# A change to a kernel

A Trainium2 kernel in raw Bass. Each change is traced through the code before it is run; then its result is given, and at the end why.

## The inputs

From the reference program:

~~~python
kernel_name = 'mk_xattn_ffn_d2_seqx_r4_28ab5e'
~~~

The reference program's inputs, by name, type and shape:

~~~text
x: float32 [4, 512, 256]
ctx_1024: float32 [4, 512, 256]
L0_xattn_Wq: float32 [256, 256]
L0_xattn_bq: float32 [256]
L0_xattn_Wk: float32 [256, 256]
L0_xattn_bk: float32 [256]
L0_xattn_Wv: float32 [256, 256]
L0_xattn_bv: float32 [256]
L0_xattn_Er: float32 [512, 16]
L0_ffn_ln1_w: float32 [256]
L0_ffn_ln1_b: float32 [256]
L0_ffn_ln2_w: float32 [256]
L0_ffn_ln2_b: float32 [256]
L0_ffn_Wqkv: float32 [256, 768]
L0_ffn_bqkv: float32 [768]
L0_ffn_Wo: float32 [256, 256]
L0_ffn_bo: float32 [256]
L0_ffn_gate_W: float32 [256, 8]
L0_ffn_fc1_w: float32 [8, 1024, 256]
L0_ffn_fc1_b: float32 [8, 1024]
L0_ffn_fc2_w: float32 [8, 256, 1024]
L0_ffn_fc2_b: float32 [8, 256]
L1_xattn_Wq: float32 [256, 16, 64]
L1_xattn_bq: float32 [16, 64]
L1_xattn_Wk: float32 [256, 16, 64]
L1_xattn_bk: float32 [16, 64]
L1_xattn_Wv: float32 [256, 16, 64]
L1_xattn_bv: float32 [16, 64]
L1_xattn_Wo: float32 [16, 64, 256]
L1_xattn_bo: float32 [256]
L1_ffn_router_w: float32 [16, 256]
L1_ffn_router_b: float32 [16]
L1_ffn_expert_w: float32 [16, 256, 256]
~~~

## The kernel

This version passes the check below. Parts that the changes do not touch are left out, as marked.

~~~python
from contextlib import ExitStack
import concourse.bass as bass
from concourse import mybir
ALU = mybir.AluOpType
ACT = mybir.ActivationFunctionType
AX = mybir.AxisListType
F32 = mybir.dt.float32
F32R = mybir.dt.float32r
BF16 = mybir.dt.bfloat16
I32 = mybir.dt.int32
P = 128
D = 256
DK = D // P
B, S = 4, 512
T = B * S
TB = T // P
# ... lines 17 to 21 left out
E0, F0 = 8, 1024
FK = F0 // P
# ... lines 24 to 28 left out
TOP0, TOP1 = 2, 6
# ... lines 30 to 32 left out
NT0 = TOP0 * T // P + E0
NTAB = TB + E0 * E0 + NT0 + E0
# ... lines 35 to 94 left out
def build(nc, A, out):
    with ExitStack() as ctx:
# ... lines 97 to 104 left out
        def place(name, shape, dt, o=None):
            n = 1
            for s in shape[1:]:
                n *= s
            nbytes = n * (2 if dt == BF16 else 4)
            return nc.alloc_sbuf_tensor_at(name, shape, dt, offset=region(nbytes) if o is None else o)
        KB = 1024
# ... lines 112 to 117 left out
        rPT = region(28 * KB)
        rPb = region(8 * KB)
        rW0 = region(6 * KB)
        rWF = region(8 * KB)
        rQS = region(8 * KB)
        rnrm = region(4 * KB)
        nrm = place("nrm", [P, 4, D], F32, rnrm)
        VE = place("VE", [P, TB, H0, VW0], F32, rVE)
        Hs = place("Hs", [P, TB, D], F32, rR1)
        ON = place("ON", [P, TB, D], F32, rR1 + 16 * KB)
        EN = [place(f"EN{r}", [P, HQ, P * r + P], F32, rQB + KB * r * (r + 1)) for r in range(RT)]
        OSa = [place(f"OSa{i}", [P, S], F32, rQB + 20 * KB + 2 * KB * i) for i in range(2)]
        QPa = [place(f"QPa{i}", [P, S], F32, rQB + 24 * KB + 2 * KB * i) for i in range(3)]
        CTA = place("CTA", [P, DK, T], F32, rKT)
        SR = [place(f"SR{r}", [P, HQ, P * r + P], F32, rR1 + KB * r * (r + 1)) for r in range(RT)]
        SN = [place(f"SN{i}", [P, S], F32, rR1 + 20 * KB + 2 * KB * i) for i in range(6)]
        PTa = [[place(f"PTa{i}_{r}", [P, HQ, P * r + P], F32, rPT + 20 * KB * i + KB * r * (r + 1)) for r in range(RT)]
               for i in range(2)]
        WAq = place("WAq", [P, DK, D], F32, rWF)
        WAk = place("WAk", [P, DK, D], F32, rWF + 2 * KB)
        WAv = place("WAv", [P, DK, D], F32, rQS)
        Ka = [place(f"Ka{i}", [P, S], F32, o) for i, o in enumerate((rQS + 2 * KB, rQS + 4 * KB, rWF + 6 * KB))]
        ErP = [place("ErP0", [P, S], F32, rQS + 6 * KB), place("ErP1", [P, S], F32, rWF + 4 * KB)]
        tmpA = [place(f"tmpA{i}", [P, RT, HQ * DH0], F32, rnrm + KB * i) for i in range(2)]
        bpad = place("bpad", [P, 2, 16], F32)
        hmask = place("hmask", [P, 2], F32)
        bq0s = place("bq0s", [P, 2], F32)
        WFs = place("WFs", [P, DK, 2 * D], F32, rWF)
        WFv = place("WFv", [P, DK, D], F32, rQS)
        WO = place("WO", [P, DK, D], F32, rQS + 2 * KB)
        KP = place("KP", [P, HGS, T], F32, rQB)
        QP = [place(f"QP{i}", [P, S], F32, rKT + 2 * KB * i if i < 3 else rQS + 4 * KB) for i in range(4)]
        MX = [place(f"MX{i}", [P, RT, P], F32, rKT + 6 * KB + 2 * KB * i) for i in range(2)]
        OS = [place(f"OS{i}", [P, S], F32, rKT + 10 * KB + 2 * KB * i) for i in range(2)]
        maskw = place("maskw", [P, S], F32, rKT + 14 * KB)
        PTf = [[place(f"PTf{i}_{c}", [P, HQ, S - c * P], F32, rPT + 20 * KB * i + KB * c * (9 - c)) for c in range(RT)]
               for i in range(2)]
        dump = [place(f"dump{i}", [P, S], F32, rnrm + 2 * KB * i) for i in range(2)]
        EW = place("EW", [P, E0, (DK * F0 + FK * D)], F32, rQB)
        assert rPT + 16 * KB >= rQB + E0 * 16 * KB
        NM = place("NM", [P, TB, D], F32, rPT + 16 * KB)
        zero = place("zero", [P, 4, D], F32, rWF + 4 * KB)
# ... lines 160 to 167 stand in the diff
        rconst = place("rconst", [P, 2 * P], F32, rWF)
        rtab = place("rtab", [P, NTAB], F32, rWF + KB)
        pick = place("pick", [P, NT0, E0], F32, rWF + 2 * KB)
        prod = place("prod", [P, NT0, E0], F32, rWF + 4 * KB)
        msk = place("msk", [P, TB + 1, E0], F32, rPT + 34 * KB)
        rk = place("rk", [P, TB + 1, E0], F32, rPT + 35 * KB)
        small = [place(f"small{i}", [P, E0], F32) for i in range(4)]
        pos_f = [place(f"pos_f{i}", [P, TB], F32) for i in range(2)]
        pos = [place(f"pos{i}", [P, TB], I32) for i in range(2)]
        gpair = [place(f"gpair{i}", [P, TB], F32) for i in range(2)]
        te_f = place("te_f", [P, NT0], F32)
        te = place("te", [P, NT0], I32)
        YP = [place("YP0", [P, TB, D], F32, rQB + 16 * KB), place("YP1", [P, TB, D], F32, rPT)]
        W1 = place("W1", [P, 3, DK, H1 * DH1], F32, rR1)
        WO1 = place("WO1", [P, 8, D], F32, rR1 + 24 * KB)
        CT1 = place("CT1", [P, DK, T], F32, rKT)
        PT1 = [place(f"PTb{i}", [P, 2, RT, S], F32, rQB + 16 * KB * i) for i in range(2)]
        O1T = [place("O1T0", [P, HP, S], F32, rVE), place("O1T1", [P, HP, S], F32, rPT)]
        K1 = [place(f"K1_{i}", [P, S], F32, rPT + 16 * KB + 2 * KB * i) for i in range(2)]
        Q1 = [place(f"Q1_{i}", [P, S], F32, rPT + 20 * KB + 2 * KB * i) for i in range(2)]
        V1 = [place(f"V1_{i}", [P, RT, P], F32, rPT + 24 * KB + 2 * KB * i) for i in range(2)]
        P1 = [place(f"P1_{i}", [P, 2, S], F32, (rPb if i < 2 else rWF) + 4 * KB * (i % 2)) for i in range(4)]
        nm1 = place("nm1", [P, 4, 2], F32)
        sm1 = place("sm1", [P, 4, 2], F32)
        rc1 = place("rc1", [P, 4, 2], F32)
        rows1 = place("rows1", [P, H1 * DH1 + D], F32, rW0)
        WE = place("WE", [P, DK, E1, D], F32, rQB)
        NThi = place("NThi", [P, DK, T], F32R, rR1)
        NTlo = place("NTlo", [P, DK, T], F32R, rR1 + 16 * KB)
        WEhi = [place(f"WEhi{i}", [P, DK, 2 * D], F32R, rPT + 4 * KB * i) for i in range(2)]
        WElo = [place(f"WElo{i}", [P, DK, 2 * D], F32R, rPT + 8 * KB + 4 * KB * i) for i in range(2)]
        RW = place("RW", [P, DK, E1], F32)
        GW = place("GW", [P, DK, E0], F32)
        fc2b = place("fc2b", [E0, D], F32)
        rb_row = place("rb_row", [P, E1], F32)
        idf = place("idf", [P, P], F32)
# ... lines 204 to 220 left out
        PD = [ctx.enter_context(nc.psum_tensor(f"PS{i}", [P, 2, 512], F32)) for i in range(4)]
        PS = [PD[i // 2][:, i % 2, :] for i in range(8)]
        G = PS[6:8]
        SB, TRA = PS[2:5], PS[5:7]
        TR1, OUT1, GB = PS[4:6], PS[6], PS[7]
        NAT, MB = PS[4:7], PS[7]
        HQ8 = P // HQ
        xs = nc.dram_tensor("pair_tokens", (NT0 * P, D), F32, kind="Internal").ap()
        ys = nc.dram_tensor("pair_outputs", (NT0 * P, D), F32, kind="Internal").ap()
        rel = [[nc.dram_tensor(f"rel{i}_{r}", (P, HQ * (P * r + P)), F32, kind="Internal").ap() for r in range(RT)]
               for i in range(3)]
        ld = {k: sem("ld_" + k) for k in
              ("ctx0", "w0", "const", "x", "er", "wf", "wvo", "rows0", "late", "route", "ew", "w1", "x0", "x1", "wk0", "wv0", "ctx1", "rows1", "we0", "we")}
# ... lines 234 to 255 left out
        def wrote(ins, name, j):
            ins.then_inc(g_full[slot(name, j)[0]], 1)
# ... lines 258 to 261 left out
        def has_read(ins, name, j):
            ins.then_inc(g_free[slot(name, j)[0]], 1)
# ... lines 264 to 277 left out
        a_pl = sem("a_rel_masked")
        a_s = sem("a_scores")
        a_tt = sem("a_negmax")
        a_ex = sem("a_exp")
        a_tr = sem("a_transposed")
        a_pt = {"act": sem("a_pt_act"), "dve": sem("a_pt_dve")}
        a_pv = sem("a_pv")
        a_rc = sem("a_recip")
        a_mw = sem("a_bank_written")
        a_mr = sem("a_bank_read")
        a_x = sem("a_added")
        c_nat = sem("c_scores")
        c_max = sem("c_negmax")
        c_ex = sem("c_exp")
        c_rc = sem("c_recip")
        c_nm = sem("c_normalised")
        c_tr = sem("c_transposed")
        c_pta = sem("c_pt_head0")
        c_ptd = sem("c_pt_head1")
        c_pv = sem("c_pv")
        c_ot = sem("c_out_copied")
        c_gw = sem("c_bank_written")
        c_gr = sem("c_bank_read")
        f_nat = sem("f_scores")
        f_max = sem("f_max")
        f_st = sem("f_scores_transposed")
        f_ex = sem("f_exp")
        f_ca = sem("f_causal")
        f_pv = sem("f_pv")
        f_rc = sem("f_recip")
        f_mw = sem("f_bank_written")
        f_mr = sem("f_bank_read")
        f_mz = sem("f_max_zeroed")
        s_hb = sem("hs_plus_bias")
        s_xh = sem("x_plus_hs")
        s_xb = sem("x_plus_bo1")
        s_gate = sem("gates")
# ... lines 315 to 322 stand in the diff
        s_zero = sem("zero")
        s_xz = sem("pair_tokens_zeroed")
        s_xs = sem("pair_tokens")
        s_xin = [sem(f"moe0_xin{i}") for i in range(2)]
        s_yst = [sem(f"moe0_stored{i}") for i in range(2)]
        s_yp = [sem(f"pair_outputs{i}") for i in range(4)]
        s_rt = {k: sem("router_" + k) for k in ("mask", "in0", "exp0", "in1", "exp1")}
        s_y1 = sem("moe1_y")
        s_m1 = sem("moe1_acc")
        s_lo = sem("moe1_tokens_split")
        s_wh = sem("moe1_weights_high")
        s_ws = sem("moe1_weights_split")
        SUMS = [(0, 0)]
        for tb in range(1, TB):
            SUMS += [(tb, 0), (tb - 1, 1)]
        SUMS += [(TB - 1, 1)]
        block = ctx.enter_context(nc.Block())
        @block.sync
        def _(sp):
            tokens = A["x"].rearrange("(t p) d -> p t d", p=P)
            sp.dma_start(X[:, 0:RT], tokens[:, 0:RT]).then_inc(ld["x0"], 16)
            sp.dma_start(idf[:], A["ident"]).then_inc(ld["const"], 16)
            sp.dma_start(cols[:], A["cols"]).then_inc(ld["const"], 16)
            sp.dma_start(WAq[:], A["wq0T"].rearrange("(k p) n -> p k n", p=P)).then_inc(ld["w0"], 16)
            sp.wait_ge(s_erz, 2)
            for j in range(HQ):
                for e in range(2):
                    o = HQ8 * j + DH0 * e
                    sp.dma_start(ErP[e][o:o + DH0, :], A["ErT"]).then_inc(ld["er"], 16)
            sp.dma_start(WAk[:], A["wk0T"].rearrange("(k p) n -> p k n", p=P)).then_inc(ld["wk0"], 16)
            sp.dma_start(CTA[:], A["ctxT"].rearrange("(k p) t -> p k t", p=P)).then_inc(ld["ctx0"], 16)
            sp.dma_start(X[:, RT:], tokens[:, RT:]).then_inc(ld["x1"], 16)
            sp.dma_start(WAv[:], A["wv0T"].rearrange("(k p) n -> p k n", p=P)).then_inc(ld["wv0"], 16)
            for i, r in enumerate(("bv0", "bvf", "bof")):
                sp.dma_start(rows0[:, i], A[r].partition_broadcast(P)).then_inc(ld["rows0"], 16)
            def rel_write(n, r):
                if n < 2:
# ... lines 360 to 367 left out
            def rel_read(n, r):
# ... lines 369 to 372 left out
                skewed = bass.AP(rel[n % 3][r].tensor, P - 1, [[w - 1, P], [1, w]])
# ... lines 374 to 391 left out
            def expert_weights(e):
                sp.dma_start(EW[:, e, 0:DK * F0].rearrange("p (k f) -> p k f", k=DK),
                             A["fc1T"][e].rearrange("(k p) f -> p k f", p=P)).then_inc(ld["ew"], 16)
                sp.dma_start(EW[:, e, DK * F0:].rearrange("p (k d) -> p k d", k=FK),
                             A["fc2T"][e].rearrange("(k p) d -> p k d", p=P)).then_inc(ld["ew"], 16)
# ... lines 397 to 401 left out
            for i in range(NT0 // 4):
# ... lines 403 to 421 left out
            def load_tokens(j, s):
                sp.dma_start(xin[s][:], xs[bass.ds(j * P, P), :]).then_inc(s_xin[s], 16)
            def store_outputs(j, s):
                sp.wait_ge(s_e["ys"], j + 1)
                sp.dma_start(ys[bass.ds(j * P, P), :], ysb[s][:]).then_inc(s_yst[s], 16)
            def moe0_tile(j, s, first=False, last=False):
                if not last:
                    sp.wait_ge(s_e["xt"], j + 1)
                    load_tokens(j + 2, s)
                if not first:
                    store_outputs(j - 1, 1 - s)
            sp.wait_ge(s_xs, 16 * TOP0 * TB)
            load_tokens(0, 0)
            load_tokens(1, 1)
            moe0_tile(0, 0, first=True)
            moe0_tile(1, 1)
            with sp.Fori(1, NT0 // 2 - 1) as jp:
                for s in range(2):
                    moe0_tile(2 * jp + s, s)
            moe0_tile(NT0 - 2, 0, last=True)
            moe0_tile(NT0 - 1, 1, last=True)
            store_outputs(NT0 - 1, 1)
# ... lines 444 to 446 left out
            sp.wait_ge(s_yst[0], 16 * (NT0 // 2))
            sp.wait_ge(s_yst[1], 16 * (NT0 // 2))
# ... lines 449 to 462 left out
        def _(pool):
# ... lines 464 to 505 left out
            pool.wait_ge(s_xz, 16 * (NT0 // 4))
            pool.wait_ge(s_e["idx"], 2)
            for tb in range(TB):
                for i in range(TOP0):
                    pool.indirect_dma_start(xs, bass.IndirectOffsetOnAxis(pos[i][:, tb:tb + 1], 0), NM[:, tb, :],
                                            None).then_inc(s_xs, 16)
            for s in range(2):
                pool.wait_ge(s_yst[s], 16 * (NT0 // 2))
            for tb in range(TB):
                for i in range(TOP0):
                    pool.indirect_dma_start(YP[i][:, tb, :], None, ys,
                                            bass.IndirectOffsetOnAxis(pos[i][:, tb:tb + 1], 0))\
# ... lines 518 to 528 left out
        def _(pe):
            mm = nc.tensor.matmul
            def project(bank, w, src, n, m=P):
                for k in range(DK):
                    last = mm(bank[0:m, 0:n], w(k), src(k), start=(k == 0), stop=(k == DK - 1))
                return last
            def ln_transposes(t, name, src):
                for tb in range(TB):
                    bank = bank_for_write(pe, name, tb)
                    pe.wait_ge(ln_sem[t]["nrm"], tb + 1)
                    for k in range(DK):
                        last = nc.tensor.transpose(bank[:, k * P:k * P + P], src(tb)[:, k * P:k * P + P], idf[:])
# ... lines 541 to 548 left out
            def tokens_a(i):
                bank_a(("l", i))
                pe.wait_ge(ln_sem[0]["nrm"], 2 * i + 2)
                for k in range(DK):
                    for x in range(2):
                        last = nc.tensor.transpose(MB[:, (2 * k + x) * P:(2 * k + x + 1) * P],
                                                   nrm[:, (2 * i + x) % 4, k * P:k * P + P], idf[:])
                last.then_inc(a_mw, 1)
            def rel_scores_a(n, r):
# ... lines 558 to 563 left out
                for pr in range(2):
                    for i in range(2):
                        o = HQ8 * (2 * pr + i)
                        last = mm(PD[(2 * q + pr) % 3][:, i, 0:w], QPa[0][o:o + HQ8, r * P:r * P + P], ErP[n][o:o + HQ8, S - w:S],
# ... lines 568 to 580 left out
            def scores_a(n, u):
# ... lines 582 to 594 left out
                for i in range(2):
                    if e < NJ:
                        o = HQ8 * (2 * (1 - pr) + i)
                        rel_mm = mm(PD[0][:, i, 0:w], QPa[e // 2 % 3][o:o + HQ8, r * P:r * P + P], ErP[e % 2][o:o + HQ8, S - w:S],
                                    start=True, stop=True)
                    if n >= 0:
                        o = HQ8 * (2 * pr + i)
                        key_mm = mm(SB[(ku + i) % 3][:, 0:w], QPa[n // 2 % 3][o:o + HQ8, r * P:r * P + P],
# ... lines 603 to 607 left out
            def transposes_a(t):
# ... lines 609 to 611 left out
                for i in range(A_UPTO[t - 1] if t else 0, A_UPTO[t]):
# ... lines 613 to 615 left out
                    for x, j in enumerate(A_GROUPS[i][1]):
                        for c in range(r + 1):
                            o = (x * (r + 1) + c) * P
                            last = nc.tensor.transpose(TRA[i % 2][:, o:o + P], SN[(2 * t + j) % 6][:, c * P:c * P + P], idf[:])
                    last.then_inc(a_tr, 1)
            def values_a(n, r):
# ... lines 622 to 626 left out
                for c in range(r + 1):
                    for j in range(HQ):
                        last = mm(MB[HQ8 * j:HQ8 * j + VW0, r * P:r * P + P], VE[:, b * RT + c, head_of(g, j), :],
                                  PTa[n % 2][r][:, j, c * P:c * P + P], start=(c == 0), stop=(c == r), skip_group_check=True)
                last.then_inc(a_pv, 1)
            def out_to_tokens_a(n):
                bank_a(("o", n))
                for r in range(RT):
                    last = nc.tensor.transpose(MB[:, r * P:r * P + P], OSa[n % 2][:, r * P:r * P + P], idf[:])
# ... lines 636 to 692 left out
            def scores_f(s):
# ... lines 694 to 708 left out
                for x in range(2):
                    if s >= 0:
                        b, hg = divmod(n, HGS)
                        o = HQ8 * (2 * pr + x)
                        keys_mm = mm(PD[s % 2][:, x, 0:S - c * P], KP[o:o + HQ8, hg, b * S + c * P:b * S + c * P + P],
                                     QP[n % 4][o:o + HQ8, c * P:S], start=True, stop=True)
                    if m < NJ:
                        b, hg = divmod(m, HGS)
                        o, r = HQ8 * (2 * (1 - pr) + x), F_ROWS[i]
                        rows_mm = mm(NAT[(2 * g + x) % 3][:, 0:w], QP[m % 4][o:o + HQ8, r * P:r * P + P],
# ... lines 719 to 723 left out
            def values_f(n):
                bank_f(("p", n))
                b, hg = divmod(n, HGS)
                for c in range(RT):
                    pe.wait_ge(f_ca, n * RT + c + 1)
                    for j in range(HQ):
                        last = mm(MB[HQ8 * j:HQ8 * j + VW0, c * P:S], VE[:, b * RT + c, head_of(hg, j), :],
                                  PTf[n % 2][c][:, j, :], start=(c == 0), stop=(c == RT - 1), skip_group_check=True)
# ... lines 732 to 736 left out
            def max_to_rows(n):
                bank_f(("mx", n))
                pe.wait_ge(f_max, n * NSU + NSU)
                for r in range(RT):
                    last = nc.tensor.transpose(MB[:, r * P:r * P + P], MX[n % 2][:, r, :], idf[:])
                last.then_inc(f_mw, 1)
            def out_to_tokens(n):
                bank_f(("ot", n))
                for r in range(RT):
                    last = nc.tensor.transpose(MB[:, r * P:r * P + P], OS[n % 2][:, r * P:r * P + P], idf[:])
# ... lines 747 to 765 left out
            for tb in range(TB):
                bank = bank_for_write(pe, "ont", tb)
                pe.wait_ge(f_mr, M_AT["ot", NJ - 1] + 1)
                for k in range(DK):
                    last = nc.tensor.transpose(bank[:, k * P:k * P + P], ON[:, tb, k * P:k * P + P], idf[:])
                wrote(last, "ont", tb)
            for tb in range(TB):
                bank = bank_for_write(pe, "wo", tb)
                wait_stored(pe, "ont", tb)
                wrote(project(bank, lambda k: NT[:, k, tb * P:tb * P + P], lambda k: WO[:, k, :], D), "wo", tb)
            ln_transposes(2, "ln2", lambda tb: NM[:, tb])
            pe.wait_ge(ld["late"], 80)
            wait_all_stored(pe, "ln2")
            bank = bank_for_write(pe, "rt0", 0)
            for tb in range(TB):
                for k in range(DK):
                    last = mm(bank[:, tb * E0:tb * E0 + E0], NT[:, k, tb * P:tb * P + P], GW[:, k, :],
                              start=(k == 0), stop=(k == DK - 1), skip_group_check=True)
            wrote(last, "rt0", 0)
            pe.wait_ge(ld["route"], 32)
            pe.wait_ge(s_rt["mask"], 1)
            bank = bank_for_write(pe, "rank", 0)
            mm(bank[:, 0:(TB + 1) * E0], rconst[:, 0:P], msk[:].rearrange("p t e -> p (t e)"), start=True, stop=False,
               skip_group_check=True)
            for tb in range(TB):
                last = mm(bank[:, (tb + 1) * E0:(TB + 1) * E0].rearrange("p (t e) -> p t e", e=E0),
                          rconst[:, P:], msk[:, tb:tb + 1, :].to_broadcast([P, TB - tb, E0]),
                          start=False, stop=(tb == TB - 1), skip_group_check=True)
            wrote(last, "rank", 0)
            pe.wait_ge(s_gate, 1)
            for i in range(4):
                bank = bank_for_write(pe, "gt", i)
                for q in range(4):
                    last = nc.tensor.transpose(bank[0:E0, q * P:q * P + P], gat[:, i * 4 + q, 0:E0], idf[:])
                wrote(last, "gt", i)
            wait_all_stored(pe, "gt")
            for tb in range(TB):
                if tb >= 4:
                    pe.wait_ge(s_e["x"], tb - 3)
                mm(PS[2 + tb % 4][:, 0:D], gT[:, tb, :], fc2b[:], start=True, stop=True).then_inc(s_e["y"], 1)
            def tokens(s, count):
                pe.wait_ge(s_xin[s], count)
                for k in range(DK):
                    last = nc.tensor.transpose(PS[0][:, k * P:k * P + P], xin[s][:, k * P:k * P + P], idf[:])
# ... lines 810 to 845 stand in the diff
            tokens(0, 16)
            moe0_tile(0, 0, 16, first=True)
            moe0_tile(1, 1, 32)
            with pe.Fori(1, NT0 // 2 - 1) as jp:
                for s in range(2):
                    moe0_tile(2 * jp + s, s, 16 * jp + 16 + 16 * s)
            moe0_tile(NT0 - 2, 0, 16 * (NT0 // 2))
# ... lines 853 to 859 stand in the diff
            pe.wait_ge(ld["ctx1"], 16)
            def bank1(use):
                if G_AT[use]:
                    pe.wait_ge(c_gr, G_AT[use])
                return GB
            def keys_c(m):
                b, p = divmod(m, HP)
                project(bank1(("k", m)), lambda k: W1[:, 1, k, p * P:p * P + P], lambda k: CT1[:, k, b * S:b * S + S], S)\
                    .then_inc(c_gw, 1)
            def queries_c(m):
                b, p = divmod(m, HP)
                project(bank1(("q", m)), lambda k: W1[:, 0, k, p * P:p * P + P], lambda k: NT[:, k, b * S:b * S + S], S)\
                    .then_inc(c_gw, 1)
            def values_to_bank(m):
                b, p = divmod(m, HP)
                bank = bank1(("v", m))
                for c in range(RT):
                    for k in range(DK):
                        last = mm(bank[:, c * P:c * P + P], CT1[:, k, b * S + c * P:b * S + c * P + P],
                                  W1[:, 2, k, p * P:p * P + P], start=(k == 0), stop=(k == DK - 1), skip_group_check=True)
                last.then_inc(c_gw, 1)
            def project_out(i):
                b, q = divmod(i, RT)
                pe.wait_ge(c_ot, HP * (b + 1))
                bank = bank1(("o", i))
                for p in range(HP):
                    last = mm(bank[:, 0:D], O1T[b % 2][:, p, q * P:q * P + P], WO1[:, p, :], start=(p == 0),
                              stop=(p == HP - 1))
                last.then_inc(c_gw, 1)
            def scores_c(s):
                m, r = divmod(s, RT)
                if r == 0:
                    pe.wait_ge(c_gr, G_AT["q", m] + 1)
                if s >= 2:
                    pe.wait_ge(c_ex, s - 1)
                for j in range(2):
                    o = DH1 * j
                    last = mm(PD[s % 2][:, j, :], Q1[m % 2][o:o + DH1, r * P:r * P + P], K1[m % 2][o:o + DH1, :],
                              start=True, stop=True)
                last.then_inc(c_nat, 1)
            def transposes_c(s):
                pe.wait_ge(c_nm, s + 1)
                for j in range(2):
                    if s:
                        pe.wait_ge(c_ptd if j else c_pta, s)
                    for c in range(RT):
                        last = nc.tensor.transpose(TR1[j][:, c * P:c * P + P], P1[s % 4][:, j, c * P:c * P + P], idf[:])
                    last.then_inc(c_tr, 1)
            def values_c(i):
# ... lines 909 to 915 left out
                for j in range(2):
                    o = DH1 * j
                    last = mm(OUT1[o:o + DH1, :], V1[m % 2][:, c, o:o + DH1], PT1[m % 2][:, j, c, :], start=(c == 0),
                              stop=(c == RT - 1), skip_group_check=True)
# ... lines 920 to 945 left out
            for tb in range(TB):
                for k in range(DK):
                    last = mm(bank[:, tb * E1:tb * E1 + E1], NT[:, k, tb * P:tb * P + P], RW[:, k, :],
                              start=(k == 0), stop=(k == DK - 1), skip_group_check=True)
            wrote(last, "rt1", 0)
            with pe.Fori(0, E1 // 4) as eq:
                for i in range(2):
                    pe.wait_ge(s_ws, eq * 2 + i + 1)
                    for tb in range(TB):
# ... lines 955 to 959 left out
                        for n, (x, w) in enumerate(parts):
                            for k in range(DK):
                                last = mm(PS[tb % 8][:], x[:, k, t], w[i][:, k, :], start=(n + k == 0),
# ... lines 963 to 965 left out
        def _(act):
            af = nc.scalar.activation
            def ln_part(t, name, w=None, bcol=None, transposed=True, split=False):
                act.wait_ge(ln_sem[t]["var"], 1)
                af(sd[:], mv[:, :, 1], ACT.Sqrt, bias=eps_c[:, 0:1]).then_inc(ln_sem[t]["sd"], 1)
                for tb in range(TB if transposed else 0):
                    bank = bank_for_read(act, name, tb)
                    if split:
                        af(NThi[:, :, tb * P:tb * P + P], bank[:, 0:D].rearrange("p (k q) -> p k q", k=DK), ACT.Copy)
                    for k in range(DK):
                        if w is None:
                            last = af(NT[:, k, tb * P:tb * P + P], bank[:, k * P:k * P + P], ACT.Identity)
                        else:
                            last = af(NT[:, k, tb * P:tb * P + P], bank[:, k * P:k * P + P], ACT.Identity,
# ... lines 980 to 982 left out
            def sqrt_a(i, tb0, tb1):
                act.wait_ge(ln_sem[0]["var"], i + 1)
                af(sd[:, tb0:tb1], mv[:, tb0:tb1, 1], ACT.Sqrt, bias=eps_c[:, 0:1]).then_inc(ln_sem[0]["sd"], 1)
            def tokens_a(i):
                act.wait_ge(a_mw, A_W["l", i] + 1)
                af(NT[:, :, 2 * i * P:2 * (i + 1) * P], MB[:].rearrange("p (k t) -> p k t", k=DK), ACT.Copy).then_inc(a_mr, 1)
            def rel_copy_first(n, r):
# ... lines 990 to 992 left out
                af(to[:, 0:2, :], PD[2 * q % 3][:, :, 0:w], ACT.Copy).then_inc(a_en, 1)
            def queries_a(m):
                act.wait_ge(a_mw, A_W["q", m] + 1)
                af(QPa[m % 3][:], MB[:], ACT.Identity, scale=DH0 ** -0.5, bias=bq0s[:, m % 2:m % 2 + 1])\
                    .then_inc(a_mr, 1)
            def keys_a(m):
                act.wait_ge(a_mw, A_W["k", m] + 1)
                for e in range(2):
                    last = af(Ka[(2 * m + e) % 3][:], MB[:], ACT.Identity, scale=hmask[:, e:e + 1],
                              bias=bpad[:, e, 2 + m % 2:3 + m % 2])
                last.then_inc(a_mr, 1)
            def rel_copy(n, u):
# ... lines 1005 to 1010 left out
                af(EN[r][:, h:h + 2, :], PD[0][:, :, 0:P * r + P], ACT.Copy).then_inc(a_en, 1)
            def exp_a(n, u):
                w, ku = P * (u // 2) + P, n * NSU + 2 * u
                for i in range(2):
                    act.wait_ge(a_tt, ku + i + 1)
                    sn = SN[(ku + i) % 6][:, 0:w]
                    af(sn, sn, ACT.Exp, bias=nm[:, (ku + i) % 16:(ku + i) % 16 + 1], scale=-1.0).then_inc(a_ex, 1)
            def weights_a(t):
                n, u = divmod(t, NUA)
                r, pr = divmod(u, 2)
                for i in range(A_UPTO[t - 1] if t else 0, A_UPTO[t]):
                    _, js, who, _ = A_GROUPS[i]
                    if who == "act":
# ... lines 1024 to 1029 left out
                        af(PTa[n % 2][r][:, j:j + len(js), :], TRA[i % 2][:, 0:len(js) * (r + 1) * P], ACT.Copy)\
                            .then_inc(a_pt[who], 1)
            def copy_out_a(n):
# ... lines 1033 to 1035 left out
                af(OSa[n % 2][:], MB[:], ACT.Copy).then_inc(a_mr, 1)
# ... lines 1037 to 1069 left out
            for m in range(NJ // 2):
                b, half = divmod(m, 2)
                bank = bank_for_read(act, "kvf", m)
                for e in range(2):
                    last = af(KP[:, 2 * half + e, b * S:b * S + S], bank[:], ACT.Identity, scale=hmask[:, e:e + 1],
                              bias=bpad[:, e, 14 + half:15 + half])
                has_read(last, "kvf", m)
            def queries_f(m):
# ... lines 1078 to 1081 left out
                for e in range(2):
                    last = af(QP[(2 * m + e) % 4][:], MB[:], ACT.Identity, scale=hmask[:, e:e + 1],
                              bias=bpad[:, e, 12 + half:13 + half])
                last.then_inc(f_mr, 1)
            def exp_f(s):
# ... lines 1087 to 1091 left out
                af(PTf[n % 2][c][:, 2 * pr:2 * pr + 2, :], PD[s % 2][:, :, 0:S - c * P], ACT.Exp, scale=DH0 ** -0.5)\
                    .then_inc(f_ex, 1)
            def copy_out(n):
                act.wait_ge(f_pv, n + 1)
                if n >= 2:
                    act.wait_ge(f_mw, M_W["ot", n - 2] + 1)
                af(OS[n % 2][:], MB[:], ACT.Copy).then_inc(f_mr, 1)
            wait_all_stored(act, "kvf")
            queries_f(0)
            for n in range(NJ + 1):
                for u in range(NUF):
                    if u == P_STEP + 1 and n:
                        copy_out(n - 1)
                    if n < NJ:
                        exp_f(n * NUF + u)
                    if u == Q_STEP and n % 2 == 0 and n + 2 < NJ:
                        queries_f((n + 2) // 2)
            for tb in range(TB):
                bank = bank_for_read(act, "ont", tb)
                has_read(af(NT[:, :, tb * P:tb * P + P], bank[:, 0:D].rearrange("p (k q) -> p k q", k=DK),
                            ACT.Copy), "ont", tb)
            ln_part(2, "ln2", COLS["ln2w"], COLS["ln2b"])
            act.wait_ge(s_rt["in0"], 1)
            af(lg2[:, :, 0:E0], lg2[:, :, 0:E0], ACT.Exp).then_inc(s_rt["exp0"], 1)
            for i in range(4):
                bank = bank_for_read(act, "gt", i)
                has_read(af(gT[:, i * 4:i * 4 + 4, :], bank[0:E0, :].rearrange("p (q c) -> p q c", q=4), ACT.Copy),
                         "gt", i)
            def tokens(j):
                act.wait_ge(s_e["xt"], j + 1)
                for k in range(DK):
                    w, bcol = COLS["ln2w"] + k, COLS["ln2b"] + k
                    last = af(xT[:, k, :], PS[0][:, k * P:k * P + P], ACT.Identity, scale=cols[:, w:w + 1],
                              bias=cols[:, bcol:bcol + 1])
                last.then_inc(s_e["xT"], 1)
            def moe0_tile(j, s, last=False):
# ... lines 1128 to 1137 stand in the diff
            moe0_tile(0, 0)
            moe0_tile(1, 1)
            with act.Fori(1, NT0 // 2 - 1) as jp:
                for s in range(2):
                    moe0_tile(2 * jp + s, s)
            moe0_tile(NT0 - 2, 0)
            moe0_tile(NT0 - 1, 1, last=True)
            ln_part(3, "ln3")
            def keys_c(m):
                act.wait_ge(c_gw, G_AT["k", m] + 1)
                c = COLS["bk1"] + m % HP
                af(K1[m % 2][:], GB[:], ACT.Identity, bias=cols[:, c:c + 1]).then_inc(c_gr, 1)
            def exp_c(s):
                act.wait_ge(c_max, s + 1)
                if s >= 4:
                    act.wait_ge(c_tr, 2 * s - 6)
                    act.wait_ge(c_rc, s - 3)
                for j in range(2):
                    last = af(P1[s % 4][:, j, :], PD[s % 2][:, j, :], ACT.Exp, bias=nm1[:, s % 4, j:j + 1],
                              accum_out=sm1[:, s % 4, j:j + 1])
                last.then_inc(c_ex, 1)
            def weights_c(s):
                m, r = divmod(s, RT)
                act.wait_ge(c_tr, 2 * s + 1)
                if r == 0 and m >= 2:
                    act.wait_ge(c_pv, m - 1)
                af(PT1[m % 2][:, 0, :, r * P:r * P + P], TR1[0][:].rearrange("p (c q) -> p c q", c=RT), ACT.Copy)\
                    .then_inc(c_pta, 1)
            keys_c(0)
            for s in range(NST + 8):
                m, r = divmod(s, RT)
                if s < NST:
                    exp_c(s)
                if 2 <= s < NST + 2:
                    weights_c(s - 2)
                if r == 0 and ("k", m + 1) in G_AT:
                    keys_c(m + 1)
                if r == 1 and m >= 2:
                    b, p = divmod(m - 2, HP)
                    act.wait_ge(c_pv, m - 1)
                    af(O1T[b % 2][:, p, :], OUT1[:], ACT.Copy).then_inc(c_ot, 1)
            ln_part(4, "ln4", split=True)
            act.wait_ge(s_rt["in1"], 1)
            af(lg2[:, :, 0:E1], lg2[:, :, 0:E1], ACT.Exp).then_inc(s_rt["exp1"], 1)
        @block.vector
        def _(dve):
            v = nc.vector
            done = [0]
            def link(ins):
                done[0] += 1
                ins.then_inc(chain, 1)
                dve.wait_ge(chain, done[0])
            def ln_part(t, name, src, dst, ready=None, first=0):
                for tb in range(first, TB):
# ... lines 1192 to 1239 left out
            link(v.tensor_reduce(hmask[:], idf[:].rearrange("p (j e d) -> p e j d", e=2, j=HQ), AX.XY, ALU.add))
# ... lines 1241 to 1385 left out
            ins = v.tensor_copy(lg[:, :, 0:E0], bank[:, 0:TB * E0].rearrange("p (t e) -> p t e", e=E0))
            has_read(ins, "rt0", 0)
# ... lines 1388 to 1393 left out
            dve.wait_ge(s_xz, 16 * (NT0 // 4))
            link(v.memset(msk[:], 0.0))
            top_mask(E0, TOP0)
# ... lines 1397 to 1410 left out
            link(v.tensor_tensor(lg2[:, 0:E0, 0:TB], rk[:, TB, :].unsqueeze(2).to_broadcast([P, E0, TB]),
                                 k128.unsqueeze(1).to_broadcast([P, E0, TB]), ALU.is_gt))
            link(v.tensor_reduce(tiles[:], lg2[:, 0:E0, 0:TB], AX.X, ALU.add))
            link(v.tensor_tensor(lg2[:, 0:E0, 0:E0], tiles[:].unsqueeze(1).to_broadcast([P, E0, E0]), upto, ALU.mult))
            link(v.tensor_reduce(ends[:], lg2[:, 0:E0, 0:E0], AX.X, ALU.add))
            link(v.tensor_tensor(diff[:], ends[:], tiles[:], ALU.subtract))
            link(v.tensor_scalar(starts[:], diff[:], float(P), 1.0, ALU.mult, ALU.add))
            link(v.tensor_tensor(rk[:, 0:TB, :], rk[:, 0:TB, :], starts[:].unsqueeze(1).to_broadcast([P, TB, E0]),
                                 ALU.add))
            link(v.tensor_tensor(rk[:, 0:TB, :], rk[:, 0:TB, :], msk[:, 0:TB, :], ALU.mult))
            link(v.tensor_reduce(pos_f[0][:], rk[:, 0:TB, :], AX.X, ALU.max))
            link(v.tensor_reduce(gA[:], rk[:, 0:TB, :], AX.X, ALU.add))
            link(v.tensor_tensor(pos_f[1][:], gA[:], pos_f[0][:], ALU.subtract))
            for i in range(TOP0):
                v.tensor_scalar(pos[i][:], pos_f[i][:], 1.0, None, ALU.subtract).then_inc(s_e["idx"], 1)
            for i in range(TOP0):
                link(v.tensor_tensor(lg2[:, :, 0:E0], rk[:, 0:TB, :], over(pos_f[i][:], E0), ALU.is_equal))
                link(v.tensor_tensor(lg2[:, :, 0:E0], lg2[:, :, 0:E0], gat[:, :, 0:E0], ALU.mult))
                link(v.tensor_reduce(gpair[i][:], lg2[:, :, 0:E0], AX.X, ALU.add))
            each = jtab.unsqueeze(2).to_broadcast([P, NT0, E0])
            link(v.tensor_tensor(pick[:], ends[:].unsqueeze(1).to_broadcast([P, NT0, E0]), each, ALU.is_le))
            link(v.tensor_reduce(te_f[:], pick[:], AX.X, ALU.add))
            link(v.tensor_scalar(te_f[:], te_f[:], float(E0 - 1), None, ALU.min))
            v.tensor_copy(te[:], te_f[:]).then_inc(s_e["te"], 1)
            link(v.tensor_tensor(pick[:], te_f[:].unsqueeze(2).to_broadcast([P, NT0, E0]),
                                 etab.unsqueeze(1).to_broadcast([P, NT0, E0]), ALU.is_equal))
            dve.wait_ge(ld["late"], 80)
            for f in range(FK):
                link(v.tensor_tensor(prod[:], pick[:], B1[:, f, :].unsqueeze(1).to_broadcast([P, NT0, E0]), ALU.mult))
                link(v.tensor_reduce(B1t[:, :, f], prod[:], AX.X, ALU.add))
            for tb in range(TB):
                dve.wait_ge(s_e["y"], tb + 1)
                dve.wait_ge(s_xh, tb + 1)
                v.tensor_tensor(X[:, tb], PS[2 + tb % 4][:, 0:D], X[:, tb], ALU.add).then_inc(s_e["x"], 1)
            def outputs(j, s, stored):
                dve.wait_ge(s_e["yp"], j + 1)
# ... lines 1447 to 1472 stand in the diff
                dve.wait_ge(s_yp[tb // 4], 8 * 16)
                for i in range(TOP0):
                    link(v.scalar_tensor_tensor(X[:, tb], YP[i][:, tb, :], gpair[i][:, tb:tb + 1], X[:, tb],
                                                ALU.mult, ALU.add))
            ln_part(3, "ln3", lambda tb: X[:, tb], lambda tb: nrm[:, tb % 4], ready=combine)
            def queries_c(m):
                dve.wait_ge(c_gw, G_AT["q", m] + 1)
                c = COLS["bq1"] + m % HP
                v.tensor_scalar(Q1[m % 2][:], GB[:], cols[:, c:c + 1], DH1 ** -0.5, ALU.add, ALU.mult).then_inc(c_gr, 1)
            def values_c(m):
                dve.wait_ge(c_gw, G_AT["v", m] + 1)
                p = m % HP
                v.tensor_tensor(V1[m % 2][:], GB[:].rearrange("p (c d) -> p c d", c=RT),
                                rows1[:, p * P:p * P + P].unsqueeze(1).to_broadcast([P, RT, P]), ALU.add).then_inc(c_gr, 1)
            def negmax_c(s):
                dve.wait_ge(c_nat, s + 1)
                if s >= 4:
                    dve.wait_ge(c_ex, s - 3)
                v.tensor_reduce(nm1[:, s % 4, :], PD[s % 2][:], AX.X, ALU.max, negate=True).then_inc(c_max, 1)
            def recip_c(s):
                dve.wait_ge(c_ex, s + 1)
                v.reciprocal(rc1[:, s % 4, :], sm1[:, s % 4, :]).then_inc(c_rc, 1)
            def normalise_c(s):
                dve.wait_ge(c_rc, s + 1)
                for j in range(2):
                    last = v.tensor_scalar(P1[s % 4][:, j, :], P1[s % 4][:, j, :], rc1[:, s % 4, j:j + 1], None, ALU.mult)
                last.then_inc(c_nm, 1)
            def weights_c(s):
                m, r = divmod(s, RT)
                dve.wait_ge(c_tr, 2 * s + 2)
                if r == 0 and m >= 2:
                    dve.wait_ge(c_pv, m - 1)
                v.tensor_copy(PT1[m % 2][:, 1, :, r * P:r * P + P], TR1[1][:].rearrange("p (c q) -> p c q", c=RT))\
                    .then_inc(c_ptd, 1)
            def add_out(i):
                dve.wait_ge(c_gw, G_AT["o", i] + 1)
# ... lines 1509 to 1531 left out
            def split_weights(pair, i):
                w = WE[:, :, bass.ds(2 * pair, 2), :].rearrange("p k e n -> p k (e n)")
# ... lines 1534 to 1563 left out
            def turn(eq, i, last=False):
                for tb, o in SUMS:
# ... lines 1566 to 1570 left out
                    v.scalar_tensor_tensor(X[:, tb], PS[tb % 8][:, o * D:o * D + D],
                                           gat_flat[:, bass.ds(4 * eq + 2 * i + tb * E1 + o, 1)], X[:, tb],
# ... lines 1573 to 1576 left out
            with dve.Fori(0, E1 // 4 - 1) as eq:
# ... lines 1578 to 1581 left out
def kernel(**inputs):
# ... lines 1583 to 1599 left out
    arrays = {
# ... lines 1601 to 1609 left out
        "fc1b": x["L0_ffn_fc1_b"].reshape(E0, FK, P).transpose(2, 1, 0),
        "rconst": np.concatenate([p[:, None] < p[None, :], np.ones((P, P), bool)], axis=1).astype(f),
        "rtab": np.tile(np.concatenate([P * np.arange(TB), np.tri(E0).reshape(-1), np.arange(NT0), np.arange(E0)])
# ... lines 1613 to 1628 left out
~~~

## The check

Each version is built for the chip and then run in the instruction-level simulator with its race detector on. The run must end, and the outputs must be finite and agree with the reference within bounds. A version can fail by a data race, a semaphore race, a deadlock, NaN or inf, wrong values, a read of memory that it has not written, or a refusal by the build. The simulator fills memory that was never written with NaN and refuses most reads of bytes that still belong to an earlier tile.

## Change 1, to the kernel above

~~~diff
--- before.py
+++ after.py
@@ -160,8 +160,8 @@
         xin = [place(f"xin{i}", [P, D], F32, rW0 + KB * i) for i in range(2)]
         ysb = [place(f"ysb{i}", [P, D], F32, rW0 + 2 * KB + KB * i) for i in range(2)]
         xT = place("xT", [P, DK, P], F32, rW0 + 4 * KB)
-        hS = place("hS", [P, F0], F32, rWF)
-        hT = place("hT", [P, FK, P], F32, rWF + 4 * KB)
+        W1c = [place(f"W1c{i}", [P, DK * F0], F32, rPT + 16 * KB + 8 * KB * i) for i in range(2)]
+        hT = [place(f"hT{i}", [P, FK, P], F32, rWF + 4 * KB * i) for i in range(2)]
         B1 = place("B1", [P, FK, E0], F32)
         B1t = place("B1t", [P, NT0, FK], F32, rPT + 32 * KB)
         b1c = [place(f"b1c{i}", [P, FK], F32) for i in range(2)]
@@ -315,8 +315,7 @@
         s_e = {k: sem("moe0_" + k) for k in
                ("y", "x",
                 "xt", "xT",
-                "f", "hS",
-                "tr", "hT",
+                "f", "hT", "w",
                 "yp", "ys",
                 "b1",
                 "idx", "te")}
@@ -810,36 +809,33 @@
                 last.then_inc(s_e["xt"], 1)
             def expert_of(j):
                 return pe.value_load(te[0:1, bass.ds(j, 1)])
-            def down(j, e):
+            def down(j, s, e):
                 pe.wait_ge(s_e["hT"], j + 1)
                 for f in range(FK):
                     o = DK * F0 + f * D
-                    last = mm(PS[5][:, 0:D], hT[:, f, :], EW[:, bass.ds(e, 1), o:o + D].rearrange("p e d -> p (e d)"),
+                    last = mm(PS[5][:, 0:D], hT[s][:, f, :], EW[:, bass.ds(e, 1), o:o + D].rearrange("p e d -> p (e d)"),
                               start=(f == 0), stop=(f == FK - 1))
                 last.then_inc(s_e["yp"], 1)
             def moe0_tile(j, s, xin_count, first=False, last=False):
                 e = expert_of(j)
                 e_last = None if first else expert_of(j - 1)
                 pe.wait_ge(s_e["xT"], j + 1)
-                for hf in range(2):
+                pe.wait_ge(s_e["w"], j + 1)
+                if not isinstance(j, int) or j >= 2:
+                    pe.wait_ge(s_e["hT"], j - 1)
+                for f in range(FK):
                     for k in range(DK):
-                        o = k * F0 + hf * 512
-                        ins = mm(PS[1 + hf][:], xT[:, k, :],
-                                 EW[:, bass.ds(e, 1), o:o + 512].rearrange("p e f -> p (e f)"),
-                                 start=(k == 0), stop=(k == DK - 1))
-                    ins.then_inc(s_e["f"], 1)
+                        o = k * F0 + f * P
+                        ins = mm(PS[1 + 2 * s + f // 4][:, f % 4 * P:f % 4 * P + P], W1c[s][:, o:o + P], xT[:, k, :],
+                                 start=(k == 0), stop=(k == DK - 1), skip_group_check=True)
+                    if f % 4 == 3:
+                        ins.then_inc(s_e["f"], 1)
                 if not last:
                     tokens(1 - s, xin_count)
                 if not first:
                     if not isinstance(j, int) or j >= 2:
                         pe.wait_ge(s_e["ys"], j - 1)
-                    down(j - 1, e_last)
-                for hf in range(2):
-                    pe.wait_ge(s_e["hS"], 2 * j + 1 + hf)
-                    for q in range(4):
-                        f = hf * 4 + q
-                        ins = nc.tensor.transpose(PS[3 + hf][:, q * P:q * P + P], hS[:, f * P:f * P + P], idf[:])
-                    ins.then_inc(s_e["tr"], 1)
+                    down(j - 1, 1 - s, e_last)
             pe.wait_ge(s_e["x"], TB)
             pe.wait_ge(s_e["te"], 1)
             pe.wait_ge(ld["ew"], 32 * E0)
@@ -853,7 +849,7 @@
             moe0_tile(NT0 - 1, 1, 0, last=True)
             e_last = expert_of(NT0 - 1)
             pe.wait_ge(s_e["ys"], NT0 - 1)
-            down(NT0 - 1, e_last)
+            down(NT0 - 1, 1, e_last)
             ln_transposes(3, "ln3", lambda tb: nrm[:, tb % 4])
             wait_all_stored(pe, "ln3")
             pe.wait_ge(ld["w1"], 64)
@@ -1128,10 +1124,12 @@
                 if not last:
                     tokens(j + 1)
                 act.wait_ge(s_e["b1"], j + 1)
+                if not isinstance(j, int) or j >= 2:
+                    act.wait_ge(s_e["yp"], j - 1)
                 for f in range(FK):
                     if f % 4 == 0:
-                        act.wait_ge(s_e["tr"], 2 * j + 1 + f // 4)
-                    ins = af(hT[:, f, :], PS[3 + f // 4][:, f % 4 * P:f % 4 * P + P], ACT.Gelu,
+                        act.wait_ge(s_e["f"], 2 * j + 1 + f // 4)
+                    ins = af(hT[s][:, f, :], PS[1 + 2 * s + f // 4][:, f % 4 * P:f % 4 * P + P], ACT.Gelu,
                              bias=b1c[s][:, f:f + 1])
                 ins.then_inc(s_e["hT"], 1)
             tokens(0)
@@ -1447,26 +1445,34 @@
                 if stored is not None:
                     dve.wait_ge(s_yst[s], stored)
                 v.tensor_copy(ysb[s][:], PS[5][:, 0:D]).then_inc(s_e["ys"], 1)
-            def moe0_tile(j, s, stored, first=False):
+            def expert_to_fixed(j, s, used):
+                e = dve.value_load(te[0:1, bass.ds(j, 1)])
+                if used is not None:
+                    dve.wait_ge(s_e["f"], used)
+                v.tensor_copy(W1c[s][:], EW[:, bass.ds(e, 1), 0:DK * F0].rearrange("p e f -> p (e f)")).then_inc(s_e["w"], 1)
+            def moe0_tile(j, s, stored, first=False, last=False):
+                if not last:
+                    expert_to_fixed(j + 1, 1 - s, None if first else 2 * j)
                 if not isinstance(j, int) or j >= 2:
                     dve.wait_ge(s_e["hT"], j - 1)
                 v.tensor_scalar(b1c[s][:], B1t[:].rearrange("p j f -> p (j f)")[:, bass.ds(j * FK, FK)], 0.0, None,
                                 ALU.add).then_inc(s_e["b1"], 1)
-                for hf in range(2):
-                    dve.wait_ge(s_e["f"], 2 * j + 1 + hf)
-                    if not first and hf == 0:
-                        dve.wait_ge(s_e["tr"], 2 * j)
-                    v.tensor_copy(hS[:, hf * 512:hf * 512 + 512], PS[1 + hf][:]).then_inc(s_e["hS"], 1)
                 if not first:
                     outputs(j - 1, 1 - s, stored)
             dve.wait_ge(s_e["x"], TB)
+            dve.wait_ge(s_e["te"], 1)
+            dve.wait_ge(ld["ew"], 32 * E0)
+            dve.wait_ge(s_xs, 16 * TOP0 * TB)
+            expert_to_fixed(0, 0, None)
             moe0_tile(0, 0, None, first=True)
             moe0_tile(1, 1, None)
             moe0_tile(2, 0, None)
             moe0_tile(3, 1, 16)
-            with dve.Fori(2, NT0 // 2) as jp:
+            with dve.Fori(2, NT0 // 2 - 1) as jp:
                 for s in range(2):
                     moe0_tile(2 * jp + s, s, 16 * jp - 16 + 16 * s)
+            moe0_tile(NT0 - 2, 0, 16 * (NT0 // 2) - 32)
+            moe0_tile(NT0 - 1, 1, 16 * (NT0 // 2) - 16, last=True)
             outputs(NT0 - 1, 1, 16 * (NT0 // 2) - 16)
             dve.wait_ge(ld["rows1"], 32)
             def combine(tb):
~~~

### Trace

1. Hunks in order.
 - Buffers: `hS` goes. `W1c0/1` appear at `rPT + 16 KB` and `rPT + 24 KB`, 8 KB each. `hT` becomes two 4 KB slots at `rWF` and `rWF + 4 KB`.
 - Semaphores: `hS` and `tr` go, `w` comes.
 - PE: `down` takes slot `s`. The first layer now writes the transposed hidden state to banks `1 + 2*s + f // 4`, and the transposes go.
 - ACT: waits on `yp` and `f`, reads the new banks, writes `hT[s]`.
 - DVE: `expert_to_fixed` copies an expert's fc1 into `W1c[s]`, the `hS` copies go, the startup waits grow, and the last two tiles are peeled.

2. Does the new matmul compute the same thing? `W1c[s][:, o:o + P]` with `o = k * F0 + f * P` is [128 of D, 128 of F], and `xT[:, k, :]` is [128 of D, 128 tokens]. lhsT.T @ rhs is [F, tokens], exactly what the removed transposes produced. `hT[s][:, f, :]` then serves as lhsT in `down`, giving [tokens, D]. The bias `b1c[s][:, f:f+1]` is per partition, that is per F row. Shapes and values agree.

3. Four groups share one bank, each with `start=(k == 0)`. The Trainium skill's PSUM page says a starting matmul clears the bits of the whole 2 KiB bank, not the data, and that harm comes when another group is still open. Here f=0 runs k=0 and k=1 before f=1 starts, so every group is complete when its bits are cleared. At k=1 the bits of its own 128 columns were just set by k=0, so it adds. Four times 128 fp32 fills one bank exactly.

4. Who owns the bytes of `W1c`? Its 16 KB is exactly that of `NM` (16*256*4 = 16384 B at `rPT + 16 KB`). `NM`'s last printed readers are the Pool scatters. DVE now has `dve.wait_ge(s_xs, 16 * TOP0 * TB)` = 512, the full count of 32 DMAs, before the first copy. The PE transposes of `NM` precede the router logits, which DVE consumed long before. `EW` ends at or below `rPT + 16 KB` by the assert, so source and destination do not overlap. `B1t` begins at `rPT + 32 KB`, just past. Later tenants `K1`, `Q1`, `V1` and `P1[0]` are written only after projections that PE issues after its last tile. Lines 204 to 220 are left out; a tenant there that is live while `NM` is would already have met `NM`.

5. Is `hT[0]` at `rWF` overwriting live data? `rconst` is read by PE's rank matmuls, ahead of tile 0 on PE. `rtab`, `pick` and `prod` are read by DVE before the tile loop. ACT's first write waits for `b1 >= 1`, incremented by DVE after those linked instructions. `zero` under `hT[1]` was consumed before `s_xz`, which DVE waited for. All are covered by ACT's waits on `b1` and `f`.

6. The DVE register load: `te` is written with `.then_inc(s_e["te"], 1)`, and DVE waits for `te >= 1` before `value_load`. `EW` is complete at `ld["ew"] >= 256`, every increment counted. The copy is fp32, SBUF to SBUF, 2048 elements; a dynamic slice on DVE already occurs for `B1t`. Nothing illegal shows.

7. `W1c` reuse, by numbers. Before tile 0: tile 0 into slot 0, `w`=1. DVE tile 0: tile 1 into slot 1, no wait, first use, `w`=2. DVE tile 1: tile 2 into slot 0 after `f >= 2`, PE tile 0 finished. DVE tile 20: tile 21 into slot 1 after `f >= 40`, and PE tile 19 raises `f` to 40. DVE tile 38: tile 39 into slot 1 after `f >= 76`, PE tile 37. Tile 39 has `last=True`. `w` totals 40 and PE waits up to 40.

8. PSUM reuse. Tile j writes banks 1,2 or 3,4; tile j-2's reader is ACT, and `pe.wait_ge(s_e["hT"], j - 1)` needs tiles 0 to j-2 finished. Within a tile, ACT reads bank 1+2s after `f >= 2j+1` while PE writes 2+2s: distinct banks. Increments sit on the last matmul of each bank and matmuls complete in program order. Bank 5 keeps `ys >= j-1` before `down(j-1)`. Startup: `x >= 16` clears banks 2 to 5. At the end, `down(39)` waits `hT >= 40`, so ACT is out of banks 3,4 before `ln_transposes`.

9. `hT[s]` reuse: ACT tile j waits `yp >= j-1`, which is `down(j-2)` complete. `down(j-1, 1 - s)` reads the other slot: tile 1 reads `hT[0]`, tile 39 reads `hT[0]` for 38, and the tail reads `hT[1]` for 39. Correct. `xT` is single, but ACT rewrites it only after `xt`, raised by transposes issued after tile j's matmuls. `b1c[s]` keeps its `hT >= j-1`.

10. Could the waits close a cycle? In tile j, PE needs `w >= j+1` (DVE tile j-1, before its `outputs(j-2)`) and `hT >= j-1`. `down(j-1)` needs `hT >= j`, hence ACT tile j-1, which needs `tokens(j)` from PE tile j-1 and `b1 >= j` from DVE tile j-1. DVE tile j needs `f >= 2j` from PE tile j-1, then `yp >= j` from PE tile j. PE tile j's `ys >= j-1` comes from DVE tile j-1. ACT tile j's `yp >= j-1` is in PE tile j-1. Every edge points to an earlier tile or an earlier place in the same tile: no cycle.

11. Peeled DVE trips: the loop now covers jp 2 to 18, tiles 4 to 37. Tile 38 has `16*20 - 32` = 288, which is 16*19-16; tile 39 has 304, which is 16*19-16+16. Both match the old formula. All counts are monotone, with one incrementing engine for each of `f`, `w`, `hT`.

12. `EW` against `YP`: the gathers wait for all 640 store increments, which follow every `yp`, and those follow all `w`. Ordered.

13. No fault followed. The riskiest access is `W1c` written over `NM`; it is closed by `dve.wait_ge(s_xs, 16 * TOP0 * TB)`. The remaining doubt lies in the left-out placements and in the builder's handling of a DVE register load. The forecast is a pass.

Verdict before the run: it passes the check (chance of passing: 88 in 100).

### Result

The version passed the check. It also gave the right result on a Trainium2 chip.

## Why change 1 passed

A near version was refused by the build:

~~~text
AssertionError: a register-held lhsT / LDWEIGHTS address is not supported with float32 operands
  line 1618, in kernel: build(nc, A, out)
  line 526, in build: @block.tensor
  line 842, in _: moe0_tile(0, 0, 16, first=True)
  line 827, in moe0_tile: ins = mm(PS[1 + 2 * s + f // 4][:, f % 4 * P:f % 4 * P + P],
~~~

From that version to this one (the hunks that bear on the fault; 2 others are left out):

~~~diff
--- before.py
+++ after.py
@@ -161,4 +161,5 @@
         ysb = [place(f"ysb{i}", [P, D], F32, rW0 + 2 * KB + KB * i) for i in range(2)]
         xT = place("xT", [P, DK, P], F32, rW0 + 4 * KB)
+        W1c = [place(f"W1c{i}", [P, DK * F0], F32, rPT + 16 * KB + 8 * KB * i) for i in range(2)]
         hT = [place(f"hT{i}", [P, FK, P], F32, rWF + 4 * KB * i) for i in range(2)]
         B1 = place("B1", [P, FK, E0], F32)
@@ -315,5 +316,5 @@
                ("y", "x",
                 "xt", "xT",
-                "f", "hT",
+                "f", "hT", "w",
                 "yp", "ys",
                 "b1",
@@ -820,4 +821,5 @@
                 e_last = None if first else expert_of(j - 1)
                 pe.wait_ge(s_e["xT"], j + 1)
+                pe.wait_ge(s_e["w"], j + 1)
                 if not isinstance(j, int) or j >= 2:
                     pe.wait_ge(s_e["hT"], j - 1)
@@ -1453,11 +1461,17 @@
                     outputs(j - 1, 1 - s, stored)
             dve.wait_ge(s_e["x"], TB)
+            dve.wait_ge(s_e["te"], 1)
+            dve.wait_ge(ld["ew"], 32 * E0)
+            dve.wait_ge(s_xs, 16 * TOP0 * TB)
+            expert_to_fixed(0, 0, None)
             moe0_tile(0, 0, None, first=True)
             moe0_tile(1, 1, None)
             moe0_tile(2, 0, None)
             moe0_tile(3, 1, 16)
-            with dve.Fori(2, NT0 // 2) as jp:
+            with dve.Fori(2, NT0 // 2 - 1) as jp:
                 for s in range(2):
                     moe0_tile(2 * jp + s, s, 16 * jp - 16 + 16 * s)
+            moe0_tile(NT0 - 2, 0, 16 * (NT0 // 2) - 32)
+            moe0_tile(NT0 - 1, 1, 16 * (NT0 // 2) - 16, last=True)
             outputs(NT0 - 1, 1, 16 * (NT0 // 2) - 16)
             dve.wait_ge(ld["rows1"], 32)
~~~

The change swaps the operands of the first layer, so the expert's weights become the stationary operand (lhsT). The near version's lhsT line is not among the printed hunks; it had no `W1c`, so its lhsT was presumably `EW` sliced with `bass.ds(e, 1)`, as in the version before. Since `e` comes from `value_load`, the address is register-held and the operand is F32. The build refused exactly that mm on first meeting it, in `moe0_tile(0, 0, 16, first=True)`: "a register-held lhsT / LDWEIGHTS address is not supported with float32 operands". The rule comes from the message.

Here the mm reads `W1c[s][:, o:o + P]`. `s`, `f` and `k` are Python integers even inside `Fori`, so the address is fixed. The register-held slice moves to DVE's `v.tensor_copy(W1c[s][:], EW[...])`. In the version before, and still in `down`, `EW` with `bass.ds(e, 1)` is the moving operand, with `xT` or `hT` as lhsT.

The copy must itself be ordered. `pe.wait_ge(s_e["w"], j + 1)` orders it before its reader. `dve.wait_ge(s_e["f"], used)` with `2 * j` holds the refill until the slot's previous tile is done. `dve.wait_ge(s_xs, 16 * TOP0 * TB)` protects `NM`, whose 16 KB the slots reuse. Dropping any of these waits is not run.

The trace in hindsight. The forecast was right. Steps 4 and 7 decide it for the new buffers: the `s_xs` count of 512, `w` reaching 40 and the `f` waits recount correctly. The trace did not see why `W1c` exists: step 2 checks only the shape of the new lhsT and the product it gives, and step 13 ranks the write over `NM` as riskiest, while a register-held F32 lhsT was the operand form the build rejects. Step 6 leaned on "a dynamic slice on DVE already occurs for `B1t`". Step 4 left lines 204 to 220 open, and step 13 the DVE register load. The pass settles that the build accepts this load and that no unseen tenant made the check fail.

To carry over. When a change swaps matmul operands, check whether the new lhsT is float32 at a register-held address, which this build refuses; if it is first copied to a fixed buffer, check the waits for fill, reuse and the bytes' previous owner.
